# A change to a kernel

A Trainium2 kernel in raw Bass. Each change is traced through the code before it is run; then its result is given, and at the end why.

## The inputs

From the reference program:

~~~python
kernel_name = 'mk_adaln_ffn_d1_seqx_r4_5d9366'
~~~

The reference program's inputs, by name, type and shape:

~~~text
x: float32 [8, 256, 256]
cond_256: float32 [8, 64]
L0_cond_q_right: float32 [4, 64]
L0_cond_spectral_gate: float32 [1, 1, 1, 64]
L0_ffn_router_w: float32 [256, 8]
L0_ffn_router_b: float32 [8]
L0_ffn_w1: float32 [8, 256, 2048]
L0_ffn_b1: float32 [8, 2048]
L0_ffn_w2: float32 [8, 1024, 256]
L0_ffn_b2: float32 [8, 256]
~~~

## The kernel

This version passes the check below. Parts that the changes do not touch are left out, as marked.

~~~python
import concourse.bass as bass
from concourse import mybir
from contextlib import ExitStack
def adaln_moe_ffn_kernel(nc, x, cond, q_right, gate, router_w, router_b, w1, b1, w2, b2, out):
    F32 = mybir.dt.float32
    F32R = mybir.dt.float32r
    BF16 = mybir.dt.bfloat16
    F16 = mybir.dt.float16
    I32 = mybir.dt.int32
    ALU = mybir.AluOpType
    ACT = mybir.ActivationFunctionType
    AX = mybir.AxisListType
    P = 128
    BATCH, SEQ, DIM = x.shape
    TOK = BATCH * SEQ
    NB = TOK // P
    NE = router_w.shape[1]
    HID = w2.shape[1]
    QC = 4
    COLS = 32
    GROUPS = P // COLS
    QD = DIM // QC
    KH = DIM // P
    JH = QD // KH
    NC = HID // P
    ITEM = 512
    NSUB = ITEM // P
    SIZES = (256, 288, 320, 352, 384, 512)
    BLOCKS = [(size + P - 1) // P for size in SIZES]
    SPARE = TOK // ITEM - 1
    TAB = NE + SPARE
    UNIT = 1024
    W1U = KH * 2 * HID // UNIT
    W2U = HID // P * DIM // UNIT
    CPU1 = NC // W1U
    RING = 3
    CARRIED = NC + 1 - RING
    YB = 3
    LANDINGS = (0, 1, 2, 3, 5)
    CONSTS = 9
    BANK = (0, 1, 1, 0)
    PLACE = (0, 0, 1, 1)
    SIG_RING = 4
    BIG = 4096
    EPS = 1e-8
    x_flat = x.rearrange("b s d -> (b s) d")
    out_flat = out.rearrange("b s d -> (b s) d")
    x_rows = nc.dram_tensor("x_rows", (TOK, DIM), F32, kind="Internal").ap()
    ctx = ExitStack()
    with ctx:
        def sb(name, cols, dt=F32, rows=P):
            return ctx.enter_context(nc.sbuf_tensor(name, [rows, cols], dt))
        def ps(name):
            return ctx.enter_context(nc.psum_tensor(name, [P, 512], F32))
        def sem(name):
            return ctx.enter_context(nc.semaphore(name))
        w1_raw = sb("w1_raw", W1U * UNIT)
        w2_raw = sb("w2_raw", W2U * UNIT)
        w1_hi = sb("w1_hi", W1U * UNIT, F32R)
        w1_lo = sb("w1_lo", W1U * UNIT, F32R)
        w2_hi = sb("w2_hi", W2U * UNIT, F32R)
        w2_lo = sb("w2_lo", W2U * UNIT, F32R)
        arena = sb("arena", NB * DIM)
        x_tok = arena[:, :].rearrange("p (n d) -> p n d", n=NB)
        x_rot = x_tok
        sig = arena[:, 0:SIG_RING * ITEM].rearrange("p (c t) -> p c t", c=SIG_RING)
        u32 = arena[:, SIG_RING * ITEM:8 * ITEM].rearrange("p (c t) -> p c t", c=8 - SIG_RING)
        x_t = sb("x_t", NB * DIM)[:, :].rearrange("p (k t) -> p k t", k=KH)
        u_hi = sb("u_hi", NC * ITEM, F32R)
        u_lo = sb("u_lo", NC * ITEM, F32R)
        xr_hi = sb("xr_hi", KH * ITEM, F32R)
        xr_lo = sb("xr_lo", KH * ITEM, F32R)
        xg = sb("xg", NSUB * DIM)
        work = sb("work", NB * P)
        logits_t = sb("logits_t", ITEM)
        y_out = [sb(f"y_out{b}", NSUB * DIM) for b in range(YB)]
        b1_t = sb("b1_t", P)
        b2_all = sb("b2_all", NE * DIM)
        g_idx = sb("g_idx", TAB * NSUB, I32)
        s_idx = sb("s_idx", TAB * NSUB, I32)
        ctrl = sb("ctrl", 2 + TAB, I32)
        ident = sb("ident", P)
        iota = sb("iota", P)
        lower = sb("lower", P, BF16)
        ones16 = sb("ones16", P, BF16)
        ones = sb("ones", P)
        tok_1 = sb("tok_1", NB)
        sizes = sb("sizes", len(SIZES) - 1)
        table_warm = sb("table_warm", 1)
        rev = sb("rev", NE)
        spare_at = sb("spare_at", NE)
        mask_j = sb("mask_j", JH)
        mask_c = sb("mask_c", QC)
        taken = [0]
        def early(rows, cols):
            taken[0] += cols
            return b2_all[0:rows, taken[0] - cols:taken[0]]
        q_rows = sb("q_rows", QD, rows=13)
        b1_rows = early(P, P)
        sgn_l = early(P, 64)
        sgn_r = early(P, 64)
        q_rep = early(13, KH * P)
        qv = sb("qv", KH * 16)
        qsq = sb("qsq", KH * 16)
        nrm = sb("nrm", 4 * KH * 2)
        mats = sb("mats", 2 * KH * 16)
        prod = early(P, KH * 64)
        r_full = sb("r_full", KH * 16)
        coef = sb("coef", KH * QC)
        coef_t = sb("coef_t", KH * QC)
        rot = early(P, KH * P)
        rot_t = early(P, KH * P)
        iota16 = sb("iota16", P, BF16)
        wr = sb("wr", KH * NE)
        wr_rot = sb("wr_rot", KH * COLS)
        rb_rows = sb("rb_rows", 1)
        still = sb("still", ITEM, BF16)
        still32 = sb("still32", ITEM)
        mx = sb("mx", NB)
        rank = sb("rank", NB, I32)
        in_row = sb("in_row", NE, BF16)
        e_from = sb("e_from", NB)
        oh = sb("oh", NB * NE, BF16)
        sm = sb("sm", 8 * NE)
        slot_q = sb("slot_q", NB, I32)
        slot_r = sb("slot_r", NB, I32)
        q_at = sb("q_at", NB)
        q_fixed = sb("q_fixed", NB)
        q_spare = sb("q_spare", NB)
# ... lines 130 to 139 left out
        def part(a, at, cols):
            return a[:, at:at + cols]
        TS = TAB * NSUB
        eq, cum, pos = (part(work, a * NB * NE, NB * NE) for a in range(3))
        slot_oh = part(work, 4 * NB * NE, NB * P // 2).bitcast(F16).rearrange("p (n r) -> p n r", n=NB)
        FX = NE * NSUB
# ... lines 146 to 222 left out
        def f_size(w):
            return w & 7
        def f_expert(w):
            return (w >> 4) & (NE - 1)
        def raw_unit(u):
            return w1_raw[:, :].rearrange("p (b u f) -> p u b f", b=2 * KH, u=W1U)[:, u]
        def unit_of(w, u):
            return w[:, u * UNIT:(u + 1) * UNIT].rearrange("p (b f) -> p b f", b=2 * KH)
        def load_last(eng):
            return eng.value_load(ctrl[0:1, 0:1], min_val=NE - 1, max_val=TAB - 1)
        def if_blocks(eng, word, body):
            with eng.If(f_size(word) < BLOCKS.index(3)):
                body(2)
            with eng.Else():
                with eng.If(f_size(word) < BLOCKS.index(4)):
                    body(3)
                with eng.Else():
                    body(4)
        def word_register(eng, name):
            return eng.alloc_register(name)
        def load_word(eng, register, i):
            eng.reg_load(register, ctrl[0:1, 1 + i:2 + i])
        def this_word(eng, register):
            return eng.snap(register, min_val=0, max_val=127)
        def spare_expert(eng, i):
            return f_expert(eng.value_load(ctrl[0:1, 1 + i:2 + i], min_val=0, max_val=127))
        def wrapped(c, i):
            return i + (2 if c >= CARRIED else 1)
# ... lines 251 to 257 left out
            def load_w1(e, k):
                sp.dma_start(w1_raw[:, k * 2 * HID:(k + 1) * 2 * HID], w1_v[e, k]).then_inc(w1_loaded[k], 16)
            def load_w2(e, h):
                dst = w2_raw[:, h * UNIT:(h + 1) * UNIT].rearrange("p (c d) -> p c d", d=DIM)
                sp.dma_start(dst, w2_v[e, h]).then_inc(w2_loaded[h], 16)
            def load_tile(i, e):
                for u in range(W1U):
                    sp.wait_ge(w1_split[u], i)
                for k in range(KH):
                    load_w1(e, k)
                for h in range(W2U):
                    sp.wait_ge(w2_split, i)
                    load_w2(e, h)
# ... lines 271 to 289 left out
        def _(pool):
# ... lines 291 to 320 left out
            last.then_inc(consts_ready, 1)
            for m, size in enumerate(SIZES[:-1]):
                last = nc.gpsimd.memset(sizes[:, m:m + 1], float(size))
            last.then_inc(consts_ready, 1)
            row_bound = pool.to_reg(TOK - 1)
            links = [5]
            def link(ins):
                links[0] += 1
                ins.then_inc(pool_chain, 1)
                pool.wait_ge(pool_chain, links[0])
            G = nc.gpsimd
# ... lines 332 to 350 left out
            def gather(i):
                for s in range(NSUB):
                    nc.gpsimd.indirect_dma_start(
                        out=xg[:, s * DIM:(s + 1) * DIM], out_offset=None, in_=x_rows,
                        in_offset=bass.IndirectOffsetOnAxis(ap=g_idx[:, i * NSUB + s:i * NSUB + s + 1], axis=0),
                        bounds_check=row_bound, oob_is_err=False).then_inc(gathered[s], 16)
            def wait_gathered(i):
                for s in range(2, NSUB):
                    pool.wait_ge(gathered[s], (i + 1) * 16)
            def fetch(i):
                for s in range(NSUB):
                    nc.gpsimd.indirect_dma_start(
                        out=y_out[i % YB][:, s * DIM:(s + 1) * DIM], out_offset=None, in_=x_flat,
                        in_offset=bass.IndirectOffsetOnAxis(ap=g_idx[:, i * NSUB + s:i * NSUB + s + 1], axis=0),
                        bounds_check=row_bound, oob_is_err=False).then_inc(x_fetched[i % YB], 16)
            pool.wait_ge(x_rows_written, NB // 2 * 16)
            pool.wait_ge(idx_ready, 1)
            def scatter_block(i, s):
                nc.gpsimd.indirect_dma_start(
                    out=out_flat,
                    out_offset=bass.IndirectOffsetOnAxis(ap=s_idx[:, i * NSUB + s:i * NSUB + s + 1], axis=0),
                    in_=y_out[i % YB][:, s * DIM:(s + 1) * DIM], in_offset=None,
                    bounds_check=row_bound, oob_is_err=False).then_inc(scattered[i % YB], 16)
            def scatter(i):
                for s in (0, 3, 1, 2):
                    if PLACE[s] == 0:
                        pool.wait_ge(y_done[BANK[s]], i + 2)
                    scatter_block(i, s)
            def wait_scattered(i):
                pool.wait_ge(scattered[i % YB], (i // YB + 1) * NSUB * 16)
# ... lines 381 to 383 left out
            for i in range(NE):
# ... lines 385 to 393 left out
                else:
                    pool.wait_ge(ctrl_ready, 1)
                    last_tile = load_last(pool)
                    word_at = word_register(pool, "word_at")
                    load_word(pool, word_at, NE - 1)
                if i + 1 < NE:
                    if i + 1 >= YB:
                        wait_scattered(i + 1 - YB)
                    fetch(i + 1)
            def end_blocks(blocks):
                pool.wait_ge(last_added, 1)
                for s in range(1, min(blocks, 3)):
                    scatter_block(NE - 1, s)
                pool.wait_ge(last_added, 2)
                scatter_block(NE - 1, 0)
                if blocks == NSUB:
                    pool.wait_ge(last_added, 3)
                    scatter_block(NE - 1, 3)
                for i in range(NE - YB, NE - 1):
                    wait_scattered(i)
                pool.wait_ge(scattered[(NE - 1) % YB], ((NE - 1) // YB * NSUB + blocks) * 16)
            with pool.If(last_tile < NE):
                if_blocks(pool, this_word(pool, word_at), end_blocks)
            with pool.Else():
                scatter(NE - 1)
                for i in range(NE - YB, NE):
                    wait_scattered(i)
                for i in range(NE, TAB):
                    with pool.If(last_tile >= i):
                        gather(i)
                        fetch(i)
                        scatter(i)
                        wait_scattered(i)
        @block.scalar
        def _(act):
            act.dma_start(q_rows[8:12, :], q_right).then_inc(q_loaded, 16)
            act.dma_start(q_rows[12:13, :], gate.rearrange("a b c j -> (a b c) j")).then_inc(q_loaded, 16)
            act.dma_start(wr[:, :], router_w.rearrange("(m k) e -> m (k e)", k=KH)).then_inc(wr_loaded, 16)
            act.wait_ge(pool_chain, 1)
            for g in range(GROUPS):
                act.dma_start(rb_rows[g * COLS:g * COLS + NE, :], router_b.rearrange("(e o) -> e o", o=1))\
                    .then_inc(rb_loaded, 16)
            for f in range(NB // 2 - 1):
                if f == 0:
                    act.wait_ge(sums_ready, 1)
                    nc.scalar.activation(nrm[:, 4:8], nrm[:, 0:4], ACT.Sqrt).then_inc(roots_ready, 1)
                act.wait_ge(x_turned, f + 1)
                nc.scalar.activation(x_t[:, f % 2, (f // 2) * 512:(f // 2 + 1) * 512], turn_ps[f % 4][:, :], ACT.Copy)\
                    .then_inc(x_t_done, 1)
            def w1_hi_part(i, u):
                for k in range(KH):
                    act.wait_ge(w1_loaded[k], (i + 1) * 16)
                if i > 0:
                    act.wait_ge(a_done, (i - 1) * NC + CPU1 * (u + 1))
                nc.scalar.activation(unit_of(w1_hi, u), raw_unit(u), ACT.Copy)\
                    .then_inc(w1_hi_done[u], 1)
            def w2_hi_part(i):
                for h in range(W2U):
                    act.wait_ge(w2_loaded[h], (i + 1) * 16)
                if i > 0:
                    act.wait_ge(mm2_done, i)
                nc.scalar.activation(w2_hi[:, :], w2_raw[:, :], ACT.Copy).then_inc(w2_hi_done, 1)
            act.wait_ge(rb_loaded, GROUPS * 16)
            for half in range(2):
                cols = slice(2 * P * half, 2 * P * (half + 1))
                act.wait_ge(logits_t_ready, half + 1)
                nc.scalar.activation(logits_t[:, cols], xk_ps[half][:, cols], ACT.Identity, bias=rb_rows[:, 0:1])\
                    .then_inc(logits_t_done, 1)
            for b in range(NB // 2):
                act.wait_ge(rot_x_ready, b + 1)
                nc.scalar.activation(x_rot[:, 2 * b:2 * b + 2, :], turn_ps[b % 4][:, :].rearrange("p (n d) -> p n d", n=2),
                                     ACT.Copy).then_inc(x_rot_done, 1)
            act.wait_ge(b1_turned, 1)
            nc.scalar.activation(b1_t[:, :], early_ps[:, 0:P], ACT.Copy).then_inc(b1_t_done, 1)
            for u in range(W1U):
                w1_hi_part(0, u)
            act.sem_inc(sig_done[NC - 2], 1)
            act.sem_inc(sig_done[NC - 1], 1)
            nc.scalar.activation(table_warm[:, :], ones[:, 0:1], ACT.Sigmoid)
            def split_x(i, n):
                for k in range(KH):
                    act.wait_ge(xg_turned, i * KH + (k + 1))
                    nc.scalar.activation(xr_hi[:, k * ITEM:k * ITEM + n], xk_ps[k][:, 0:n], ACT.Copy)\
                        .then_inc(xr_hi_done[k], 1)
            def gates(i, e, c, n):
                act.wait_ge(g_done, i * NC + (c + 1))
                if c >= SIG_RING:
                    act.wait_ge(pair_free[c - SIG_RING], wrapped(c - SIG_RING, i))
                elif i > 0:
                    act.wait_ge(pair_free[c + SIG_RING], wrapped(c + SIG_RING, i - 1))
                else:
                    act.wait_ge(x_rows_written, NB // 2 * 16)
                nc.scalar.activation(sig[:, c % SIG_RING, 0:n], pair[c % RING][1][:, 0:n], ACT.Sigmoid,
                                     bias=b1_t[:, bass.ds(e * (2 * NC) + (NC + c), 1)]).then_inc(sig_done[c], 1)
            def hi_u(i, c, n):
                act.wait_ge(pair_free[c], wrapped(c, i))
                nc.scalar.activation(u_hi[:, c * ITEM:c * ITEM + n], u32[:, c % (8 - SIG_RING), 0:n], ACT.Copy)\
                    .then_inc(u_hi_done, 1)
            def gate_tile(i, e, n):
                split_x(i, n)
                if 0 < i < NE:
                    for u in range(W1U):
                        w1_hi_part(i, u)
                for c in range(NC):
                    gates(i, e, c, n)
                    if c >= 1:
                        hi_u(i, c - 1, n)
                    if c == 2 and i < NE:
                        w2_hi_part(i)
                    if c == 4 and i + 1 < NE:
                        load_word(act, word_at, i + 1)
                hi_u(i, NC - 1, n)
            act.wait_ge(ctrl_ready, 1)
            last_tile = load_last(act)
            word_at = word_register(act, "word_at")
            load_word(act, word_at, 0)
            for e in range(NE):
                if_blocks(act, this_word(act, word_at), lambda blocks: gate_tile(e, e, blocks * P))
            for i in range(NE, TAB):
                with act.If(last_tile >= i):
                    for u in range(W1U):
                        w1_hi_part(i, u)
                    w2_hi_part(i)
                    gate_tile(i, spare_expert(act, i), ITEM)
        @block.vector
        def _(dve):
            count = [0]
            def link(ins):
                count[0] += 1
                ins.then_inc(dve_chain, 1)
                dve.wait_ge(dve_chain, count[0])
            V = nc.vector
            V.memset(still[:, :], 0.0).then_inc(still_set, 1)
            V.memset(late_ps[:, :], 0.0)
            V.memset(wr_rot[:, :], 0.0)
            V.memset(still32[:, :], 0.0).then_inc(still32_set, 1)
            dve.wait_ge(q_loaded, 48)
            for k in range(KH):
                V.tensor_copy(q_rep[:, k * P:(k + 1) * P].rearrange("r (c j) -> r c j", c=QC),
                              q_rows[:, :].rearrange("r (j k) -> r k j", k=KH)[:, k].unsqueeze(1)
                              .to_broadcast([13, QC, JH])).then_inc(q_repeated, 1)
            dve.wait_ge(consts_ready, 1)
            V.tensor_reduce(mask_j[:, :], ident[:, :].rearrange("p (c j) -> p j c", c=QC), AX.X, ALU.add)
            V.tensor_reduce(mask_c[:, :], ident[:, :].rearrange("p (c j) -> p c j", c=QC), AX.X, ALU.add)
            dve.wait_ge(q_spread, 1)
            link(V.tensor_copy(qv[:, :], late_ps[:, 0:KH * 16]))
            q3 = qv[:, :].rearrange("p (k r) -> p k r", k=KH)
            s3 = qsq[:, :].rearrange("p (k r) -> p k r", k=KH)
            link(V.tensor_tensor(qsq[:, :], qv[:, :], qv[:, :], ALU.mult))
            n3 = nrm[:, 0:4].rearrange("p (k s) -> p k s", k=KH)
            V.tensor_reduce(n3[:, :, 0], s3[:, :, 0:8], AX.X, ALU.add)
            link(V.tensor_reduce(n3[:, :, 1], s3[:, :, 8:12], AX.X, ALU.add))
            V.tensor_scalar(nrm[:, 0:4], nrm[:, 0:4], EPS, None, ALU.add).then_inc(sums_ready, 1)
            dve.wait_ge(consts_ready, 2)
            ml = mats[:, 0:KH * 16].rearrange("p (k e) -> p k e", k=KH)
            mr = mats[:, KH * 16:2 * KH * 16].rearrange("p (k e) -> p k e", k=KH)
            p4 = prod[:, :].rearrange("p (k e m) -> p k e m", k=KH, m=QC)
            def signed(sgn, r0):
                for k in range(KH):
                    last = V.tensor_tensor(p4[:, k], sgn[:, :].rearrange("p (e m) -> p e m", m=QC),
                                           q3[:, k, r0:r0 + 4].unsqueeze(1).to_broadcast([P, 16, QC]), ALU.mult)
                return last
            link(signed(sgn_l, 0))
            link(V.tensor_reduce(ml, p4, AX.X, ALU.add))
            signed(sgn_r, 8)
            dve.wait_ge(roots_ready, 1)
            link(V.reciprocal(nrm[:, 8:12], nrm[:, 4:8]))
            V.tensor_reduce(mr, p4, AX.X, ALU.add)
            link(V.tensor_tensor(nrm[:, 8:12], nrm[:, 8:12], nrm[:, 0:4], ALU.mult))
            for k in range(KH):
                V.tensor_tensor(
                    prod[:, k * 64:(k + 1) * 64].rearrange("p (c d b) -> p c d b", c=QC, d=QC),
                    ml[:, k].rearrange("p (c b) -> p c b", c=QC).unsqueeze(2).to_broadcast([P, QC, QC, QC]),
                    mr[:, k].rearrange("p (b d) -> p d b", b=QC).unsqueeze(1).to_broadcast([P, QC, QC, QC]),
                    ALU.mult)
            link(V.tensor_tensor(nrm[:, 8:12], nrm[:, 8:12], nrm[:, 4:8], ALU.add))
            V.tensor_reduce(r_full[:, :], prod[:, :].rearrange("p (e b) -> p e b", b=QC), AX.X, ALU.add)
            link(V.tensor_scalar(nrm[:, 8:12], nrm[:, 8:12], 0.5, None, ALU.mult))
            r4 = r_full[:, :].rearrange("p (k c d) -> p k c d", k=KH, c=QC)
            mc = mask_c[:, :].unsqueeze(1).to_broadcast([P, QC, QC])
            pt = prod[:, 0:KH * 16].rearrange("p (k d c) -> p k d c", k=KH, d=QC)
            pc = prod[:, KH * 16:2 * KH * 16].rearrange("p (k c d) -> p k c d", k=KH, c=QC)
            for k in range(KH):
                V.tensor_tensor(pt[:, k], r4[:, k].rearrange("p c d -> p d c"), mc, ALU.mult)
                V.tensor_tensor(pc[:, k], r4[:, k], mc, ALU.mult)
            link(V.reciprocal(nrm[:, 12:16], nrm[:, 8:12]))
            V.tensor_reduce(coef_t[:, :], pt.rearrange("p k d c -> p (k d) c"), AX.X, ALU.add)
            V.tensor_reduce(coef[:, :], pc.rearrange("p k c d -> p (k c) d"), AX.X, ALU.add)
            i3 = nrm[:, 12:16].rearrange("p (k s) -> p k s", k=KH)
            link(V.tensor_tensor(nrm[:, 0:2], i3[:, :, 0], i3[:, :, 1], ALU.mult))
            link(V.tensor_tensor(nrm[:, 0:2], nrm[:, 0:2], q3[:, :, 12], ALU.mult))
            def spread(cf, mat, ready):
                c3 = cf[:, :].rearrange("p (k c) -> p k c", k=KH)
                link(V.tensor_tensor(c3, c3, nrm[:, 0:2].unsqueeze(2).to_broadcast([P, KH, QC]), ALU.mult))
                for k in range(KH):
                    V.tensor_tensor(mat[:, k * P:(k + 1) * P].rearrange("p (c j) -> p c j", c=QC),
                                    mask_j[:, :].unsqueeze(1).to_broadcast([P, QC, JH]),
                                    c3[:, k].unsqueeze(2).to_broadcast([P, QC, JH]), ALU.mult).then_inc(ready, 1)
            spread(coef_t, rot_t, rot_t_ready)
            spread(coef, rot, rot_ready)
            dve.wait_ge(wr_turned, 1)
            V.tensor_copy(wr_rot[:, :].rearrange("p (k e) -> p k e", k=KH)[:, :, 0:NE],
                          late_ps[:, 256:256 + KH * NE].rearrange("p (k e) -> p k e", k=KH)).then_inc(wr_ready, 1)
            dve.wait_ge(x_turned, NB // 2)
            V.tensor_copy(x_t[:, 1, 3 * 512:4 * 512], turn_ps[3][:, :]).then_inc(x_t_done_v, 1)
            dve.wait_ge(consts_ready, CONSTS)
            V.tensor_scalar(rev[:, :], iota[:, 0:NE], -1.0, float(NE), ALU.mult, ALU.add)
            def w1_lo_part(i, u):
                dve.wait_ge(w1_hi_done[u], i + 1)
                V.tensor_tensor(unit_of(w1_lo, u), raw_unit(u), unit_of(w1_hi[:, :].bitcast(F32), u), ALU.subtract)\
                    .then_inc(w1_split[u], 1)
            def w2_lo_part(i):
                dve.wait_ge(w2_hi_done, i + 1)
                V.tensor_tensor(w2_lo[:, :], w2_raw[:, :],
                                w2_hi[:, :].bitcast(F32), ALU.subtract).then_inc(w2_split, 1)
# ... lines 609 to 616 left out
            dve.wait_ge(logits_ready, 1)
            link(V.tensor_reduce(mx[:, :], lg, AX.X, ALU.max))
            link(V.tensor_tensor(eq[:, :].rearrange(ne, n=NB), lg, mx[:, :].unsqueeze(2).to_broadcast([P, NB, NE]),
                                 ALU.is_ge))
            link(V.tensor_tensor(eq_en, eq_en, rev_en, ALU.mult))
            link(V.tensor_reduce(mx[:, :], eq[:, :].rearrange(ne, n=NB), AX.X, ALU.max))
            link(V.tensor_tensor(oh_en, rev_en, mx[:, :].unsqueeze(1).to_broadcast([P, NE, NB]), ALU.is_equal))
            with nc.allow_low_precision("counts up to 16"):
                V.tensor_reduce(in_row[:, :], oh_en, AX.X, ALU.add).then_inc(in_row_ready, 1)
            def slot_one_hot(n):
                V.tensor_scalar(slot_oh[:, n, :], iota16[:, :], r_f[:, n:n + 1], tok_1[:, n:n + 1],
                                ALU.is_equal, ALU.mult).then_inc(slots_ready, 1)
# ... lines 629 to 644 left out
            link(V.tensor_scalar(past[:, :], slot_q[:, :], float(NSUB), float(BIG), ALU.is_ge, ALU.mult))
            link(V.tensor_tensor(q_at[:, :], q_at[:, :], e_from[:, :], ALU.add))
            slot_one_hot(0)
            link(V.tensor_tensor(q_fixed[:, :], q_at[:, :], past[:, :], ALU.add))
            def subtile_one_hot(to, first, count, at):
                return V.tensor_tensor(to[:, :].rearrange("p (n q) -> p n q", n=NB),
                                       iota16[:, first:first + count].unsqueeze(1).to_broadcast([P, NB, count]),
                                       at[:, :].unsqueeze(2).to_broadcast([P, NB, count]), ALU.is_equal)
            subtile_one_hot(q_oh, 0, FX, q_fixed).then_inc(q_oh_ready, 1)
            for n in range(1, NB):
                slot_one_hot(n)
            dve.wait_ge(moved_ready, 1)
            link(V.scalar_tensor_tensor(q_spare[:, :], past[:, :], float(NSUB) / BIG, moved[:, :], ALU.mult, ALU.mult))
            link(V.tensor_tensor(q_spare[:, :], q_spare[:, :], q_at[:, :], ALU.add))
            def indices(idx_ps, at, count):
                cols = slice(at, at + count)
                first = V.tensor_scalar(g_idx[:, cols], idx_ps, -1.0, 0.0, ALU.add, ALU.max)
                if at == 0:
                    first.then_inc(idx_ready, 1)
                link(V.tensor_scalar(idx_f[:, cols], idx_ps, 0.0, float(BIG), ALU.is_equal, ALU.mult))
                return V.scalar_tensor_tensor(s_idx[:, cols], idx_ps, -1.0, idx_f[:, cols], ALU.add, ALU.add)
            dve.wait_ge(idx_summed, 1)
            indices(early_ps[:, 0:FX], 0, FX)
            subtile_one_hot(q_oh_spare, FX, TS - FX, q_spare).then_inc(q_oh_spare_ready, 1)
            dve.wait_ge(spare_ready, 1)
            MORE = len(SIZES) - 1
            steps = sm[:, 6 * NE:7 * NE]
            bigger = ct[:, 0:NE * MORE].rearrange("p (e m) -> p e m", m=MORE)
            link(V.tensor_tensor(bigger, cnt.unsqueeze(2).to_broadcast([P, NE, MORE]),
                                 sizes[:, :].unsqueeze(1).to_broadcast([P, NE, MORE]), ALU.is_gt))
            link(V.tensor_reduce(steps, bigger, AX.X, ALU.add))
            before = ct[:, 0:SPARE * NE].rearrange("p (j e) -> p j e", e=NE)
            owner = sm[:, 7 * NE:7 * NE + SPARE]
            link(V.tensor_tensor(before, spare_end.unsqueeze(1).to_broadcast([P, SPARE, NE]),
                                 iota[:, 0:SPARE].unsqueeze(2).to_broadcast([P, SPARE, NE]), ALU.is_le))
            link(V.tensor_reduce(owner, before, AX.X, ALU.add))
            link(V.tensor_scalar(owner, owner, float(NE - 1), 16.0, ALU.min, ALU.mult))
            V.tensor_scalar(ctrl[:, 0:1], spare_end[:, NE - 1:NE], float(NE - 1), None, ALU.add)
            V.tensor_copy(ctrl[:, 1:1 + NE], steps)
            V.tensor_scalar(ctrl[:, 1 + NE:1 + TAB], owner, float(MORE), None, ALU.add)
            V.memset(ctrl[:, 1 + TAB:2 + TAB], 0).then_inc(ctrl_ready, 1)
            dve.wait_ge(idx_spare_summed, 1)
            indices(turn_ps[0][:, 0:TS - FX], FX, TS - FX).then_inc(s_idx_ready, 1)
            def split_x(i, n):
                for k in range(KH):
                    part_k = slice(k * ITEM, k * ITEM + n)
                    dve.wait_ge(xr_hi_done[k], i + 1)
                    V.tensor_tensor(xr_lo[:, part_k], xk_ps[k][:, 0:n], xr_hi[:, part_k].bitcast(F32), ALU.subtract)\
                        .then_inc(xr_lo_done[k], 1)
            def gated(i, e, c, n):
                dve.wait_ge(a_done, i * NC + (c + 1))
                dve.wait_ge(sig_done[c], wrapped(c, i))
                V.scalar_tensor_tensor(u32[:, c % (8 - SIG_RING), 0:n], pair[c % RING][0][:, 0:n], b1_t[:, bass.ds(e * (2 * NC) + c, 1)],
                                       sig[:, c % SIG_RING, 0:n], ALU.add, ALU.mult).then_inc(pair_free[c], 1)
            def lo_u(i, c, n):
                dve.wait_ge(u_hi_done, i * NC + (c + 1))
                at = c * ITEM
                V.tensor_tensor(u_lo[:, at:at + n], u32[:, c % (8 - SIG_RING), 0:n],
                                u_hi[:, at:at + n].bitcast(F32), ALU.subtract).then_inc(u_lo_done[c], 1)
            def add_b2(i, e, blocks):
                if i == 0:
                    dve.wait_ge(b2_loaded, 16)
                dve.wait_ge(x_fetched[i % YB], (i // YB + 1) * NSUB * 16)
                rows = y_out[i % YB][:, 0:blocks * DIM].rearrange("p (s d) -> p s d", s=blocks)
                V.tensor_tensor(rows, rows, b2_all[:, bass.ds(e * DIM, DIM)].unsqueeze(1).to_broadcast([P, blocks, DIM]),
                                ALU.add).then_inc(b2_added, 1)
            def bank_rows(i, h):
                rows = y_out[i % YB][:, :].rearrange("p (s d) -> p s d", s=NSUB)
                return rows[:, 1:3] if h else rows[:, 0:4:3]
            def add_rows(i):
                dve.wait_ge(mm2_done, i + 1)
                dve.wait_ge(b2_added, i + 1)
                for h in range(2):
                    half = bank_rows(i, h)
                    V.tensor_tensor(half, y_ps[h][:, :].rearrange("p (s d) -> p s d", s=2), half, ALU.add)\
                        .then_inc(y_done[h], 1)
            def add_last(i, blocks):
                dve.wait_ge(b2_added, i + 1)
                dve.wait_ge(outer_done, i + 1)
                rows = bank_rows(i, 1)[:, 0:min(blocks - 1, 2)]
                V.tensor_tensor(rows, y_ps[1][:, :].rearrange("p (s d) -> p s d", s=2)[:, 0:min(blocks - 1, 2)], rows,
                                ALU.add).then_inc(last_added, 1)
                dve.wait_ge(mm2_done, i + 1)
                for a in range(2 if blocks == NSUB else 1):
                    rows = bank_rows(i, 0)[:, a]
                    V.tensor_tensor(rows, y_ps[0][:, a * DIM:(a + 1) * DIM], rows, ALU.add).then_inc(last_added, 1)
                dve.wait_ge(last_added, 3 if blocks == NSUB else 2)
                for h in range(2):
                    dve.sem_inc(y_done[h], 1)
            def gate_tile(i, e, blocks):
                n = blocks * P
                split_x(i, n)
                if i == 0:
                    w1_lo_part(0, 2)
                elif i < NE:
                    for u in range(W1U):
                        w1_lo_part(i, u)
                for c in range(NC):
                    gated(i, e, c, n)
                    if c >= 1:
                        lo_u(i, c - 1, n)
                    if c == 1 and i == 0:
                        w1_lo_part(0, 3)
                    if c == 2 and 0 < i < NE:
                        add_rows(i - 1)
                    if c == 4 and i < NE:
                        w2_lo_part(i)
                    if c == 4 and i + 1 < NE:
                        load_word(dve, word_at, i + 1)
                    if c == 6:
                        add_b2(i, e, blocks)
                lo_u(i, NC - 1, n)
                if i == NE - 1:
                    add_last(i, blocks)
            dve.wait_ge(x_rows_written, NB // 2 * 16)
            dve.sem_inc(pair_free[NC - 2], 1)
            dve.sem_inc(pair_free[NC - 1], 1)
            dve.sem_inc(y_done[0], 1)
            dve.sem_inc(y_done[1], 1)
            dve.wait_ge(b1_t_done, 1)
            for s in range(2):
                dve.wait_ge(gathered[s], 16)
            w1_lo_part(0, 0)
            w1_lo_part(0, 1)
            dve.wait_ge(ctrl_ready, 1)
            last_tile = load_last(dve)
            word_at = word_register(dve, "word_at")
            load_word(dve, word_at, 0)
            for e in range(NE):
                if_blocks(dve, this_word(dve, word_at), lambda blocks: gate_tile(e, e, blocks))
            for i in range(NE, TAB):
                with dve.If(last_tile >= i):
                    for u in range(W1U):
                        w1_lo_part(i, u)
                    w2_lo_part(i)
                    gate_tile(i, spare_expert(dve, i), NSUB)
                    add_rows(i)
        @block.tensor
        def _(pe):
            T = nc.tensor
            def keep_warm(out, times):
                for _ in range(times):
                    T.matmul(out[:, :], still[:, 0:P], still[:, :], start=True, stop=True)
            def keep_warm_long(out, times):
                for _ in range(times):
                    T.matmul(out[:, :], still32[:, 0:P], still32[:, :], start=True, stop=True)
            visited_from = {}
            def visit(line):
                visited_from[line] = nc.cur_bb
                pe.br(f"landing{line}")
                nc.switch_bb(f"back{line}", parent=visited_from[line])
            def landing(line):
                here = nc.cur_bb
                pe.br(f"past{line}")
                nc.switch_bb(f"landing{line}", parent=visited_from[line])
                pe.nop()
                pe.br(f"back{line}")
                nc.switch_bb(f"past{line}", parent=here)
            visit(1)
            pe.wait_ge(still_set, 1)
            keep_warm(early_ps, 5)
            pe.wait_ge(consts_ready, 1)
            pe.wait_ge(q_repeated, KH)
            for k in range(KH):
                last = T.matmul(late_ps[:, k * 16:(k + 1) * 16], q_rep[:, k * P:(k + 1) * P], ident[0:13, 0:16],
                                start=True, stop=True)
            last.then_inc(q_spread, 1)
            keep_warm(early_ps, 5)
            for f in range(NB // 2):
                if f >= 4:
                    pe.wait_ge(x_t_done, f - 3)
                pe.wait_ge(x_loaded[f // 2], 16)
                for a in range(4):
                    xk = x_tok[:, 4 * (f // 2) + a, :].rearrange("p (m k) -> p k m", k=KH)
                    last = T.transpose(turn_ps[f % 4][:, a * P:(a + 1) * P], xk[:, f % 2], ident[:, :])
                last.then_inc(x_turned, 1)
                if f == 3:
                    visit(2)
                if f == 4:
                    pe.wait_ge(wr_loaded, 16)
                    pe.wait_ge(rot_t_ready, KH)
                    for k in range(KH):
                        last = T.matmul(late_ps[:, 256 + k * NE:256 + (k + 1) * NE], rot_t[:, k * P:(k + 1) * P],
                                        wr[:, k * NE:(k + 1) * NE], start=True, stop=True)
                    last.then_inc(wr_turned, 1)
            def logits(half):
                for k in range(KH):
                    tokens = x_t[:, k, half * 8 * P:(half + 1) * 8 * P].rearrange("p (j a t) -> p a j t", j=2, a=GROUPS)
                    for a in range(GROUPS):
                        last = T.matmul(xk_ps[half][a * COLS:(a + 1) * COLS, half * 2 * P:(half + 1) * 2 * P],
                                        wr_rot[:, k * COLS:(k + 1) * COLS], tokens[:, a],
                                        start=(k == 0), stop=(k == KH - 1))
                last.then_inc(logits_t_ready, 1)
            pe.wait_ge(wr_ready, 1)
            pe.wait_ge(x_t_done, 4)
            logits(0)
            pe.wait_ge(x_t_done, 7)
            pe.wait_ge(x_t_done_v, 1)
            logits(1)
            def rotate_blocks(b):
                if b >= 4:
                    pe.wait_ge(x_rot_done, b - 3)
                for n in (2 * b, 2 * b + 1):
                    for k in range(KH):
                        at = (n % 2) * DIM + k * P
                        last = T.matmul(turn_ps[b % 4][:, at:at + P], x_t[:, k, n * P:(n + 1) * P],
                                        rot[:, k * P:(k + 1) * P], start=True, stop=True)
                last.then_inc(rot_x_ready, 1)
            pe.wait_ge(rot_ready, KH)
            rotate_blocks(0)
            for g in range(NB // GROUPS):
                if g == 2:
                    visit(3)
                pe.wait_ge(logits_t_done, g // 2 + 1)
                last = T.transpose(late_ps[:, g * P:(g + 1) * P], logits_t[:, g * P:(g + 1) * P], ident[:, :])
            last.then_inc(logits_ready, 1)
            rotate_blocks(1)
            pe.wait_ge(consts_ready, CONSTS)
            pe.wait_ge(in_row_ready, 1)
            T.matmul(xk_ps[1][:, 0:NE], lower[:, :], in_row[:, :], start=True, stop=True)
            T.matmul(xk_ps[1][:, NE:2 * NE], ones16[:, :], in_row[:, :], start=True, stop=True).then_inc(ranks_ready, 1)
            for b in range(2, NB // 2):
                rotate_blocks(b)
                if b == 5:
                    visit(4)
            pe.wait_ge(b1_loaded, 16)
            T.transpose(early_ps[:, 0:P], b1_rows[:, :], ident[:, :]).then_inc(b1_turned, 1)
            landing(1)
            pe.wait_ge(b1_t_done, 1)
            pe.wait_ge(q_oh_ready, 1)
            for n in range(NB):
                pe.wait_ge(slots_ready, n + 1)
                last = T.matmul(early_ps[:, 0:FX], slot_oh[:, n, :], q_oh[:, n * FX:(n + 1) * FX],
                                start=(n == 0), stop=(n == NB - 1))
            last.then_inc(idx_summed, 1)
            visit(5)
            pe.wait_ge(still32_set, 1)
            pe.wait_ge(q_oh_spare_ready, 1)
            pe.wait_ge(x_rot_done, NB // 2)
            for n in range(NB):
                last = T.matmul(turn_ps[0][:, 0:TS - FX], slot_oh[:, n, :], q_oh_spare[:, n * (TS - FX):(n + 1) * (TS - FX)],
                                start=(n == 0), stop=(n == NB - 1))
            last.then_inc(idx_spare_summed, 1)
            keep_warm_long(late_ps, 2)
            pe.wait_ge(ctrl_ready, 1)
            last_tile = load_last(pe)
            next_word = pe.alloc_register("next_word")
            pe.reg_load(next_word, ctrl[0:1, 1:2])
            visit(6)
            keep_warm_long(late_ps, 2)
            def turn(subs, i16, end=True):
                for s in subs:
                    pe.wait_ge(gathered[s], i16)
                    for k in range(KH):
                        last = T.transpose(xk_ps[k][:, s * P:(s + 1) * P], xg[:, s * DIM + k * P:s * DIM + (k + 1) * P],
                                           ident[:, :])
                        if end and s == subs[-1]:
                            last.then_inc(xg_turned, 1)
            def turn_held(word, i16):
                with pe.If(f_size(word) >= BLOCKS.index(4)):
                    turn((3,), i16, end=False)
                with pe.If(f_size(word) >= BLOCKS.index(3)):
                    turn((2,), i16, end=False)
                turn((0, 1), i16)
            def turn_first(word, i16, load_next):
                for blocks in range(2, NSUB + 1):
                    low = BLOCKS.index(blocks)
                    high = low + BLOCKS.count(blocks)
                    with pe.If(((f_size(word) - low) & 7) < high - low):
                        for s in range(blocks - 1):
                            turn((s,), i16, end=False)
                        keep_warm_long(late_ps, 1)
                        load_next()
                        turn((blocks - 1,), i16)
                        keep_warm(late_ps, 3)
            def first_product(size, at1):
                n = SIZES[size]
                for c in range(NC):
                    if c % CPU1 == 0:
                        pe.wait_ge(w1_split[c // CPU1], at1)
                    for ag in (1, 0):
                        if c != RING - 1:
                            pe.wait_ge((pair_free, sig_done)[ag][(c - RING) % (NC + 1)], at1)
                        dst = pair[c % RING][ag][:, 0:n]
                        def w_part(w, k):
                            at = (c // CPU1) * UNIT + k * 512 + ag * 256 + (c % CPU1) * P
                            return w[:, at:at + P]
                        first_use = c == 0 and ag == 1
                        for k in range(KH):
                            if first_use:
                                pe.wait_ge(xr_hi_done[k], at1)
                            xh = xr_hi[:, k * ITEM:k * ITEM + n]
                            T.matmul(dst, w_part(w1_hi, k), xh, start=(k == 0), stop=False)
                            T.matmul(dst, w_part(w1_lo, k), xh, start=False, stop=False)
                        for k in range(KH):
                            if first_use:
                                pe.wait_ge(xr_lo_done[k], at1)
                            last = T.matmul(dst, w_part(w1_hi, k), xr_lo[:, k * ITEM:k * ITEM + n],
                                            start=False, stop=(k == KH - 1))
                        last.then_inc((a_done, g_done)[ag], 1)
            def row_blocks(subs, at1, done=None):
                for c in range(NC):
                    pe.wait_ge(u_lo_done[c], at1)
                    wv = slice(c * DIM, (c + 1) * DIM)
                    for s in subs:
                        at = c * ITEM + s * P
                        uv = slice(at, at + P)
                        dst = y_ps[BANK[s]][:, PLACE[s] * DIM:(PLACE[s] + 1) * DIM]
                        first = c == 0 and s == subs[0]
                        final = c == NC - 1 and s == subs[-1]
                        T.matmul(dst, u_hi[:, uv], w2_hi[:, wv], start=first, stop=False)
                        T.matmul(dst, u_hi[:, uv], w2_lo[:, wv], start=False, stop=False)
                        last = T.matmul(dst, u_lo[:, uv], w2_hi[:, wv], start=False, stop=final)
                if done is not None:
                    last.then_inc(done, 1)
            def second_product(word, at1):
                pe.wait_ge(w2_split, at1)
                for h in range(2):
                    pe.wait_ge(y_done[h], at1)
                with pe.If(f_size(word) >= BLOCKS.index(4)):
                    row_blocks((3,), at1)
                with pe.If(f_size(word) >= BLOCKS.index(3)):
                    row_blocks((2,), at1)
                row_blocks((1,), at1, done=outer_done)
                row_blocks((0,), at1, done=mm2_done)
            def by_size(word, low, high, body):
                if low == high:
                    body(low)
                    if low in LANDINGS:
                        landing(LANDINGS.index(low) + 2)
                    return
                middle = (low + high + 1) // 2
                with pe.If(f_size(word) < middle):
                    by_size(word, low, middle - 1, body)
                with pe.Else():
                    by_size(word, middle, high, body)
            with pe.Fori(0, TAB) as i:
                with pe.If(i <= last_tile):
                    word = pe.snap(next_word, min_val=0, max_val=127)
                    def load_next():
                        pe.reg_load(next_word, ctrl[0:1, bass.ds(i + 2, 1)])
# ... lines 986 to 990 left out
                    with pe.Else():
                        load_next()
                    by_size(word, 0, len(SIZES) - 1, lambda size: first_product(size, at1))
                    with pe.If(i < NE - 1):
                        after = pe.snap(next_word, min_val=0, max_val=127)
# ... lines 996 to 998 left out
_INS = ['x', 'cond_256', 'L0_cond_q_right', 'L0_cond_spectral_gate', 'L0_ffn_router_w', 'L0_ffn_router_b',
        'L0_ffn_w1', 'L0_ffn_b1', 'L0_ffn_w2', 'L0_ffn_b2']
_OUTS = [((8, 256, 256), 'float32')]
def kernel(**inputs):
# ... lines 1003 to 1008 left out
    for name in _INS:
        a = _np.ascontiguousarray(inputs[name])
        arrays[f"in_{name}_dram"] = a
        args.append(nc.dram_tensor(f"in_{name}_dram", a.shape, _mybir.dt.from_np(a.dtype), kind="ExternalInput").ap())
    for i, (shape, dtype) in enumerate(_OUTS):
        dt = _mybir.dt.from_np(_np.dtype(dtype))
        args.append(nc.dram_tensor(f"out_{i}_dram", shape, dt, kind="ExternalOutput").ap())
    adaln_moe_ffn_kernel(nc, *args)
    r = _run(nc, [arrays], core_ids=[0])
    got = tuple(r.results[0][f"out_{i}_dram"] for i in range(len(_OUTS)))
    return got[0]
~~~

## The check

Each version is built for the chip and then run in the instruction-level simulator with its race detector on. The run must end, and the outputs must be finite and agree with the reference within bounds. A version can fail by a data race, a semaphore race, a deadlock, NaN or inf, wrong values, a read of memory that it has not written, or a refusal by the build. The simulator fills memory that was never written with NaN and refuses most reads of bytes that still belong to an earlier tile.

## Change 1, to the kernel above

~~~diff
--- before.py
+++ after.py
@@ -25,8 +25,9 @@
     NC = HID // P
     ITEM = 512
     NSUB = ITEM // P
-    SIZES = (256, 288, 320, 352, 384, 512)
+    SIZES = (224, 256, 272, 288, 304, 320, 336, 512)
     BLOCKS = [(size + P - 1) // P for size in SIZES]
+    WIDTH = {blocks: max(size for size, b in zip(SIZES, BLOCKS) if b == blocks) for blocks in BLOCKS}
     SPARE = TOK // ITEM - 1
     TAB = NE + SPARE
     UNIT = 1024
@@ -36,7 +37,7 @@
     RING = 3
     CARRIED = NC + 1 - RING
     YB = 3
-    LANDINGS = (0, 1, 2, 3, 5)
+    LANDINGS = tuple(range(len(SIZES)))
     CONSTS = 9
     BANK = (0, 1, 1, 0)
     PLACE = (0, 0, 1, 1)
@@ -508,7 +509,7 @@
             word_at = word_register(act, "word_at")
             load_word(act, word_at, 0)
             for e in range(NE):
-                if_blocks(act, this_word(act, word_at), lambda blocks: gate_tile(e, e, blocks * P))
+                if_blocks(act, this_word(act, word_at), lambda blocks: gate_tile(e, e, WIDTH[blocks]))
             for i in range(NE, TAB):
                 with act.If(last_tile >= i):
                     for u in range(W1U):
@@ -732,7 +733,7 @@
                 for h in range(2):
                     dve.sem_inc(y_done[h], 1)
             def gate_tile(i, e, blocks):
-                n = blocks * P
+                n = WIDTH[blocks]
                 split_x(i, n)
                 if i == 0:
                     w1_lo_part(0, 2)
@@ -820,6 +821,8 @@
                 last.then_inc(x_turned, 1)
                 if f == 3:
                     visit(2)
+                if f == 6:
+                    visit(7)
                 if f == 4:
                     pe.wait_ge(wr_loaded, 16)
                     pe.wait_ge(rot_t_ready, KH)
@@ -865,8 +868,12 @@
             T.matmul(xk_ps[1][:, NE:2 * NE], ones16[:, :], in_row[:, :], start=True, stop=True).then_inc(ranks_ready, 1)
             for b in range(2, NB // 2):
                 rotate_blocks(b)
+                if b == 3:
+                    visit(8)
                 if b == 5:
                     visit(4)
+                if b == 6:
+                    visit(9)
             pe.wait_ge(b1_loaded, 16)
             T.transpose(early_ps[:, 0:P], b1_rows[:, :], ident[:, :]).then_inc(b1_turned, 1)
             landing(1)
~~~

### Trace

1. The hunks, in order.
- `SIZES` goes from six to eight values. This touches `BLOCKS`, the tile `sizes`, `MORE`, the view `bigger` of `ct`, the 3-bit `f_size` field and `by_size`.
- `WIDTH` is new: the largest size per block count.
- `LANDINGS` becomes 0..7, so `by_size` emits landings 2..9.
- ScalarE `gate_tile` receives `WIDTH[blocks]` instead of `blocks * P`. This touches `xr_hi`, `sig`, `u_hi` and the reads of `xk_ps`, `pair`, `u32`.
- VectorE `gate_tile` uses `n = WIDTH[blocks]`. This touches `xr_lo`, `u32`, `u_lo`.
- `visit(7)`, `visit(8)`, `visit(9)` are added on the TensorE queue.

2. Constants. DIM = 256, TOK = 2048, NB = 16, SPARE = 3. `gates` waits on `pair_free[c + SIG_RING]` for c up to 3, which fits NC = 8. `b1_t` has 128 columns indexed by `e * (2 * NC)`, which fits NE = 8. `BLOCKS` = [2, 2, 3, 3, 3, 3, 3, 4], so `BLOCKS.index(3)` = 2 and `BLOCKS.index(4)` = 7. `WIDTH` = {2: 256, 3: 336, 4: 512}. The old widths were 256, 384, 512, so only the three-block case changes: 384 becomes 336.

3. Does the size index fit its field? `steps` counts thresholds passed among `MORE` = 7, giving 0..7, and `w & 7` holds that. A spare word is at most 7·16 + 7 = 119, inside `max_val=127`, and bit 3 stays clear of `f_expert`. A count of 300 passes 224, 256, 272, 288: index 4, size 304. Counts 337..512 give index 7, four blocks.

4. Do the engines agree on the block count? `if_blocks` gives 2 for index 0..1, 3 for 2..6, 4 for 7. In `turn_first`, blocks 2 tests `(f & 7) < 2`, blocks 3 tests `((f - 2) & 7) < 5`, blocks 4 tests `((f - 7) & 7) < 1`. For f = 0 the second gives 6 and the third 1; for f = 7 the second gives 5. Exactly one branch fires in each case. `second_product` uses the same two indices. Each branch increments `a_done`, `g_done`, `sig_done`, `pair_free`, `u_lo_done` once per c regardless of n, so every wait value stands.

5. `sizes` grows to 7 columns; the GpSimd loop writes all of them and increments `consts_ready` once on `last`, leaving `CONSTS` = 9 intact. Does `bigger = ct[:, 0:NE * MORE]`, now 56 columns against 40, fit in `ct`? The allocation of `ct` is in lines left out, so it is not decided here.

6. Landings. `by_size` over 0..7 emits `landing(2)` to `landing(9)`, each needing `visited_from[line]`. Visits 1..6 exist; f == 6 lies in `range(8)`, and b == 3 and b == 6 lie in `range(2, 8)`, so 7, 8, 9 are all recorded before the `Fori`. A visit is a branch, a `nop` and a branch back, with no operand and no semaphore. Its neighbours keep their increments on the engine instructions (`last.then_inc(x_turned, 1)`, `last.then_inc(rot_x_ready, 1)`), so no order is moved.

7. First product. `first_product` reads `xr_hi[:, k * ITEM:k * ITEM + n]` with n = `SIZES[size]`, at most `WIDTH[blocks]`, and `split_x` writes 0:`WIDTH`. Covered. The widths 272, 304, 336 are even multiples of 16 and fit one bank. Conversely `gates` and `gated` read `pair[...][:, 0:336]` while the matmul wrote perhaps 0:272; and 0:256 where it wrote 0:224. Such wider PSUM reads also occurred before (384 against 288) and depend on what earlier filled those banks; the aliasing of `pair` is left out. The new range 224:256 is open only as far as that aliasing goes.

8. Second product: who writes what `row_blocks` reads? It reads `uv = slice(at, at + P)` with `at = c * ITEM + s * P`. For a three-block tile `row_blocks((2,), at1)` runs with s = 2, so its first matmul `T.matmul(dst, u_hi[:, uv], w2_hi[:, wv], start=first, stop=False)` takes `u_hi` columns 256:384 at c = 0, 2304:2432 at c = 4, 3840:3968 at c = 7. The only writer is `hi_u`: `u_hi[:, c * ITEM:c * ITEM + n]`, now columns 0:336 of each chunk. `lo_u` likewise writes `u_lo[:, at:at + n]` to 336. Columns 336:384 of each chunk, 48 columns or 192 bytes per partition, are read and not written by this tile.

9. Does an earlier write cover them? The printed memsets touch `still`, `late_ps`, `wr_rot`, `still32`, `sizes` and `ctrl`. `u_hi` and `u_lo` are separate `sb` tensors, not views of `arena`, `work` or `b2_all`. Only a four-block tile (n = 512) writes those columns, and it must come before the first three-block tile. No printed line initialises them; the left-out GpSimd setup cannot be counted on. The old `blocks * P` was the expression that made the write width equal the read width.

10. Is the three-block branch taken? Counts sum to 2048 over 8 experts, mean 256. Unless all equal 256, some expert exceeds 256. The input draw is not printed. With moderate spread, several experts fall in 257..336 and few exceed 336; the gap closes only if an expert above 336 precedes every three-block expert in index order. That is the less likely case.

11. Following the read. `u_hi` is the stationary operand, so its column m becomes output partition m, as the Trainium skill's page "TensorE: Matmul & The Clock Gate" states with `lhsT.T @ rhs`. Unwritten columns 336:384 hold NaN and land in partitions 80..127 of `y_ps[1]`, columns 256:512 (`BANK[2]` = 1, `PLACE[2]` = 1). `add_rows` adds that bank into `y_out` block 2. These partitions are slots 336..383, past the token count (at most 336). For empty slots `indices` sees `idx_ps` = 0 and sets `s_idx` = −1 + 4096 = 4095, above `row_bound` = 2047, and `oob_is_err=False` drops the row. The NaN therefore never reaches `out`; it exists only in PSUM and `y_out`. The offence itself is the matmul's read of never-written SBUF.

12. Races. Is the read of 336:384 unordered against a write? The next `hi_u` that could write there waits on `pair_free`, behind that tile's first product, which follows the previous second product on TensorE; these waits are untouched. The narrower accesses are subsets of the former ones.

13. Weighing. The build appears sound as printed, with the width of `ct` the one open point; an overflow there would be met at build time but rests on unseen lines. The fault that the printed lines do show is the read of `u_hi` and `u_lo` columns 336:384 in `row_blocks((2,), at1)` at the first three-block tile. It does not depend on schedule, only on routing counts. The read precedes the NaN it produces, and the scatter discards those rows, so a pass is possible if only outputs are judged or a four-block tile comes first. The forecast is a failure by a read of never-written memory, with NaN on the way second.

Verdict before the run: it reads memory that it has not written, or goes out of bounds (chance of passing: 27 in 100).

### Result

The version read memory that it had not written, or went out of bounds.

~~~text
RuntimeError: Attempt to read data for sbuf tensor u_hi (id: 14) accessed memory that's partially uninitialized
~~~

## Trying a fix

Step 8 found it: the message's u_hi, partially uninitialized, matches columns 336:384 of each chunk, read by `row_blocks((2,), at1)` but unwritten under `WIDTH[3]`; `u_lo` has the same gap. A repair can supply finite values once, before the products, leaving the narrower widths alone.

~~~diff
--- before.py
+++ after.py
@@ -768,4 +768,9 @@
             w1_lo_part(0, 0)
             w1_lo_part(0, 1)
+            dve.wait_ge(still32_set, 1)
+            tail = 3 * P - WIDTH[3]
+            for u_part in (u_hi, u_lo):
+                V.tensor_copy(u_part[:, :].rearrange("p (c t) -> p c t", c=NC)[:, :, WIDTH[3]:3 * P],
+                              still32[:, 0:NC * tail].rearrange("p (c t) -> p c t", c=NC))
             dve.wait_ge(ctrl_ready, 1)
             last_tile = load_last(dve)
~~~

The copies put zeros from `still32`, 8 times 48 = 384 of its 512 columns, into both gaps. VectorE makes them before any `pair_free` or `u_lo_done` increment of a tile, so ScalarE's later writes and TensorE's reads come after them. Later full-width tiles leave finite values. Remaining risks are a left-out alias of `u_hi` or `u_lo`, and stale PSUM columns read beyond the narrower product. Both look less likely than a pass. Chance of passing: 82 in 100.

The patched version passed the check.

The run confirms that zeros in the gaps end the refusal, with races and values in order; it was not run on a chip. The patch cures the fault and keeps the eight `SIZES` and the narrower three-block width on both engines, at the price of two more VectorE copies before VectorE's own wait on `ctrl_ready`. It fills for `WIDTH[3]` alone: a `WIDTH[2]` below 256 would need the same. The `u_lo` copy was not tested alone. The doubt about an alias rests on left-out lines.

## Why change 1 failed

The rule comes from the message and the check: every byte that a plain matmul reads must have been written, whether or not its result is kept. Before the change `blocks * P` protected these lines, since it made the write as wide as the whole blocks that `row_blocks` reads.

By the code, a chip's output would not be harmed (not run): the rows that the stale columns feed are dropped by the scatter.

The trace in hindsight. Step 8 decided it. One clause of step 7 is false as worded: 272, 304 and 336 are 17, 19 and 21 times 16, so odd multiples of 16, which has no bearing on the fault. Steps 2, 5, 7, 9 and 12 rested on left-out lines, step 10 on a guess at routing counts. The patched version keeps the eight `SIZES`, `bigger` at 56 columns, the new visits and the wider reads of `pair`, so the doubts of steps 5 and 7 were no faults in the simulator. The refusal shows that no left-out line had filled the gap in `u_hi` (step 9), and that a three-block tile ran before any four-block tile (step 10). The doubt of step 13 closes too: the simulator refuses the read itself, before the NaN path of step 11 starts.

To carry over. When a change trims the width that a producer writes below a whole number of 128-column blocks, list each reader of those buffers and compare its slice with the new width; a matmul that takes the buffer in whole blocks as its stationary operand still reads the tail, even where those output rows are later dropped.
